# A change to a kernel

A Trainium2 kernel in Tile. Each change is traced through the code before it is run; then its result is given, and at the end why.

## The inputs

From the reference program:

~~~python
kernel_name = 'mk_decoder_preln_d1_seqx_r4_f050b2'
~~~

The reference program's inputs, by name, type and shape:

~~~text
x: float32 [2, 512, 1024]
ctx_4096: float32 [2, 1024, 1024]
L0_attn_w_in: float32 [2568, 1024]
L0_attn_conv_w: float32 [1536, 4]
L0_attn_conv_b: float32 [1536]
L0_attn_A_log: float32 [8]
L0_attn_D: float32 [8]
L0_attn_dt_bias: float32 [8]
L0_attn_w_out: float32 [1024, 1024]
L0_attn_ln1_w: float32 [1024]
L0_attn_ln2_w: float32 [1024]
L0_attn_gate_w: float32 [3584, 1024]
L0_attn_up_w: float32 [3584, 1024]
L0_attn_down_w: float32 [1024, 3584]
L0_xattn_x1_scale: float32 [1]
L0_xattn_x1_zp: float32 [1]
L0_xattn_x2_scale: float32 [1]
L0_xattn_x2_zp: float32 [1]
L0_ffn_w1: float32 [3584, 1024]
L0_ffn_mean_w1: float32 [3584, 1024]
L0_ffn_w2: float32 [1024, 3584]
L0_ffn_mean_w2: float32 [1024, 3584]
L0_ffn_w3: float32 [3584, 1024]
L0_ffn_mean_w3: float32 [3584, 1024]
~~~

## The kernel

This version passes the check below. Parts that the changes do not touch are left out, as marked.

~~~python
from contextlib import ExitStack, nullcontext
import numpy as np
import concourse.bass as bass
import concourse.bacc as bacc
import concourse.tile as tile
from concourse import mybir
from concourse.bass_utils import run_bass_kernel_spmd
from concourse.masks import make_identity
F32 = mybir.dt.float32
BF16 = mybir.dt.bfloat16
AF = mybir.ActivationFunctionType
ALU = mybir.AluOpType
AX = mybir.AxisListType
PSUM = bass.MemoryType.PSUM
P = 128
NB = 2
L = 512
D = 1024
KC = D // P
NT = NB * L // P
TPB = L // P
INTER = 3584
GW = 256
NG = INTER // GW
# ... lines 25 to 33 left out
def decoder(ctx, tc, a, out):
    nc = tc.nc
    const = ctx.enter_context(tc.tile_pool(name="const", bufs=1))
    xpool = ctx.enter_context(tc.tile_pool(name="xres", bufs=1))
    small = ctx.enter_context(tc.tile_pool(name="small", bufs=3))
    acts = ExitStack()
    actp = acts.enter_context(tc.tile_pool(name="actT", bufs=2))
    xr, pairs = [], []
    for t in range(NT):
        if t % 2 == 0:
            pairs.append(xpool.tile([P, 2, D], F32, tag=f"x{t}", name=f"x{t}"))
# ... lines 45 to 98 left out
    def to_feature_major(name, pool, src, dst, t, w=None, tag="tr", split=True):
        c = (t % TPB) * P
        for half in range(2):
# ... lines 102 to 106 left out
            if w is None:
                nc.scalar.copy(d, ps)
            elif half == 0 or not split:
                wb = w[:, half * 4 : half * 4 + 4].unsqueeze(2).to_broadcast([P, 4, P])
# ... lines 111 to 114 left out
    def act_tiles(name):
        return [actp.tile([P, KC, L], F32, tag="act", name=f"{name}{b}") for b in range(NB)]
# ... lines 117 to 148 left out
    def tiles_waited(**kw):
        return tc.tile_pool(reuse_waits="tile", **kw)
    A_SLOT = {1: 0, 2: 1, 4: 2, 5: 3, 6: 4, 7: 5, 3: 6}
    B_SLOT = {1: 0, 2: 1, 3: 2, 5: 3, 6: 4, 7: 5, 4: 6}
    def add(out_, x, y):
        return nc.vector.tensor_tensor(out_, x, y, ALU.add)
    def sub(out_, x, y):
        return nc.vector.tensor_tensor(out_, x, y, ALU.subtract)
    def act_blocks(name, act, tiles):
        b11, b21 = act[0][:, :4, :], act[0][:, 4:, :]
        b12, b22 = act[1][:, :4, :], act[1][:, 4:, :]
        t2, t3, t4 = tiles
        for c in range(TPB):
            cs = slice(c * P, c * P + P)
            sub(t3[:, :, cs], b22[:, :, cs], b12[:, :, cs])
            sub(b12[:, :, cs], b12[:, :, cs], b11[:, :, cs])
            sub(t2[:, :, cs], b22[:, :, cs], b12[:, :, cs])
            sub(t4[:, :, cs], b21[:, :, cs], t2[:, :, cs])
        return {1: b11, 2: b21, 3: b22, 4: t4, 5: b12, 6: t2, 7: t3}
    def weight_blocks(pool, name, w):
        a11, a12 = w[:, :4, :P], w[:, 4:, :P]
        a21, a22 = w[:, :4, P:], w[:, 4:, P:]
        s = pool.tile([P, 3, 4, P], F32, tag="s", name=f"{name}s")
        s2, s3, s4 = (s[:, i, :, :] for i in range(3))
        sub(s3, a11, a21)
        add(a21, a21, a22)
        sub(s2, a21, a11)
        sub(s4, a12, s2)
        return {1: a11, 2: a12, 3: s4, 4: a22, 5: a21, 6: s2, 7: s3}
    psum = ctx.enter_context(tiles_waited(name="bank", bufs=1, space=PSUM))
    def bank(k, name, shape=(P, 512)):
        return psum.tile(list(shape), F32, tag=f"k{k}", name=name)
    class BlockProduct:
        def __init__(self, places, pl, name, A, B, copied=lambda ins: None):
            self.places, self.pl, self.name, self.A, self.B = places, pl, name, A, B
            self.banks = {}
            self.copied = copied
        def mm(self, x, i, onto=False):
            if x not in self.banks:
                self.banks[x] = bank(self.places["abcd".index(x)], f"{self.name}{x}")
            for k in range(4):
                nc.tensor.matmul(
                    self.banks[x], self.A[i][:, k, :], self.B[i][:, k, :],
                    start=not onto and k == 0, stop=k == 3, skip_group_check=onto,
                )
        def t(self, x):
            return self.pl["p1" if x in ("p1", "c11") else "tmp"].tile([P, L], F32, tag="tmp", name=f"{self.name}{x}")
        def begin(self):
            self.mm("a", 1)
            self.p1 = self.t("p1")
            self.copied(nc.scalar.copy(self.p1, self.banks["a"]).ins)
        def c11(self):
            self.mm("a", 2, True)
        def others(self, then=lambda: None):
# ... lines 203 to 205 left out
            add(u2, self.p1, ps["b"])
# ... lines 207 to 209 left out
            add(u3, self.p1, ps["b"])
# ... lines 211 to 214 left out
            self.last = nc.vector.tensor_tensor(u2, u2, ps["c"], ALU.add).ins
            return ps["a"], u2, u3, c22
        def whole(self):
            self.begin()
            return self.others(self.c11)
    def down_blocks(b, t, fix=lambda fn: fn()):
        b12, b11, b21, b22 = (b[:, i, :] for i in range(4))
        t1, t2, t3, t4 = (t[:, i, :] for i in range(4))
        fix(lambda: sub(t3, b22, b12))
        fix(lambda: sub(t1, b12, b11))
        fix(lambda: sub(t2, b22, t1))
        fix(lambda: sub(t4, b21, t2))
    def hidden_blocks(h):
        a11, a12, a22, a21, s2, s3, s4 = (h[:, i, :] for i in range(7))
        on_dve(lambda: sub(s3, a11, a21))
        on_dve(lambda: add(a21, a21, a22))
        on_dve(lambda: sub(s2, a21, a11))
        on_dve(lambda: sub(s4, a12, s2))
    def gate_up(pl, i, after=None):
        with tc.issue_after(after) if after else nullcontext():
            return [load_w(pl[("w", "w1")[i % 2]], "w", a[x][i], f"{x}{i}") for x in ("gate_w", "up_w")]
    traced = nc.cur_bb.bb.instructions
    last = {}
    act_last, dve_last, pe_last = [], [], []
    def ordered(last_, fn):
        with tc.issue_after(last_[0]) if last_ and last_[0] else nullcontext():
# ... lines 241 to 246 left out
    def on_dve(fn):
        return ordered(dve_last, fn)
    def on_pe(fn):
        with tc.issue_after(pe_last[0]) if pe_last and pe_last[0] else nullcontext():
            fn()
        if pe_last:
            pe_last[:] = [last_on(mybir.EngineType.PE)]
    def last_on(engine):
        return next(ins for ins in reversed(traced) if ins.engine == engine)
    def in_turn(*parts):
        for part in parts:
            with tc.issue_after(last["pe"]) if "pe" in last else nullcontext():
                part()
            last["pe"] = last_on(mybir.EngineType.PE)
    POOLS = dict(t8=1, w=2, w1=2, raw=2, ap=1, hp=1, o1=1, o12=2, o67=1, px=2, s23=1, s4=2, y12=1, y67=1, y54=1, ex=1, b4=2, t4=1)
    def open_pools(g, name, names, counts={}, **kw):
        return {x: g.enter_context(tiles_waited(name=f"{name}{x}", bufs=counts.get(x, POOLS[x]), **kw)) for x in names}
    def first_two(name, act, pl, i, gw, uw, banks):
        O = pl["o12" if "o12" in pl else "o1"].tile([P, 2, 2, L], F32, tag="o", name=f"{name}o12_{i}")
        ps = []
        def step(p, x, w):
            if not p:
                ps.append(bank(banks[x], f"{name}a{x}_{i}"))
            def product():
# ... lines 271 to 279 left out
    FFN = (("w1", "mean_w1"), ("w3", "mean_w3"), ("w2", "mean_w2"))
# ... lines 281 to 283 left out
    class SecondDiffs:
        count = 2 * W2_EARLY
        def __init__(self, raw, base, sg):
            self.raw, self.base, self.sg = raw, base, sg
# ... lines 288 to 292 left out
        def load(self, n):
            i, hs = self.halves(n)
            for to, x in ((self.raw, "w2"), (self.base, "mean_w2")):
                nc.sync.dma_start(to[n % 2], a[x][i].rearrange("p a b -> p (a b)")[:, hs])
        def step(self, at):
# ... lines 298 to 300 left out
            if n:
                i, hs = self.halves(n - 1)
                w, v = self.raw[(n - 1) % 2], self.base[(n - 1) % 2]
                sg, c16 = self.sg
                b, k = divmod(n - 1, KC)
                with tc.issue_after(at):
# ... lines 307 to 315 left out
            if n < self.count:
                w = self.raw[n % 2]
# ... lines 318 to 327 left out
    with ExitStack() as m:
        zp = m.enter_context(tiles_waited(name="z", bufs=4))
        rows = m.enter_context(tiles_waited(name="rows", bufs=3))
        scan, proj = ExitStack(), ExitStack()
        right = dict(side="right")
        cp = scan.enter_context(tiles_waited(name="C", bufs=2, **right))
        xb = scan.enter_context(tiles_waited(name="xb", bufs=2, **right))
        wk = scan.enter_context(tiles_waited(name="work", bufs=2, **right))
        dtp = scan.enter_context(tiles_waited(name="dt", bufs=1, **right))
        wa = proj.enter_context(tiles_waited(name="wa", bufs=3))
        sp = proj.enter_context(tiles_waited(name="wsum", bufs=2))
        pl = {
            "p1": proj.enter_context(tiles_waited(name="wp1", bufs=2)),
            "tmp": proj.enter_context(tiles_waited(name="wtmp", bufs=3)),
        }
        turn = [0]
        class trans:
            places = (6, 7)
            @classmethod
            def tile(cls, shape, _, tag, name):
                turn[0] += 1
                return bank(cls.places[turn[0] % len(cls.places)], name, shape)
# ... lines 350 to 372 left out
        def first_turned(t):
            c, h1 = (t % TPB) * P, h1s.pop(t)
            for half in range(2):
# ... lines 376 to 380 left out
                if half == 0:
                    on_dve(lambda: nc.vector.tensor_tensor(d, ps, ln1[:, :4].unsqueeze(2).to_broadcast([P, 4, P]), ALU.mult))
# ... lines 383 to 396 left out
        ws.append(load_win(0, 1))
        ln2, convw, convb, dtb, alog, dskip, quant = load_small()
        ws.append(load_win(0, 2))
        act_last[:] = dve_last[:] = [None]
# ... lines 401 to 409 left out
        def norms(first, n, turned):
            st = first_stats(first)
            for t in range(first, first + n + 2):
                if t < first + n:
                    first_scale(t, st)
                if t + 1 < first + n:
                    st = first_stats(t + 1)
                if t < first + n:
# ... lines 418 to 498 left out
                acc = wk.tile([P, L], F32, tag="tmp", bufs=4, name=f"acc{g}_{i}{j}_{b}")
# ... lines 500 to 514 left out
        def project(g, *tiles):
            for i in tiles:
                w = load_win(g, i)
                A = weight_blocks(sp, f"p{g}{i}", w)
# ... lines 519 to 540 left out
            nc.tensor.matmul(cb, o["B"][:, cols], o["C"][:, :, cols], start=True, stop=True)
# ... lines 542 to 554 left out
                xs = wk.tile([P, HPG, P], F32, tag="tmp", bufs=4, name=f"xs{nm}")
# ... lines 556 to 568 left out
            ys = wk.tile([P, HPG, P], F32, tag="tmp", bufs=4, name=f"ys{nm}")
# ... lines 570 to 587 left out
        proj.close()
        scanned(1)
        scan.close()
        o = m.enter_context(tiles_waited(name="wout", bufs=1))
# ... lines 592 to 596 left out
        s2, t2 = (o.tile([P, 4, 512], F32, tag=x, name=x) for x in ("os2", "ot2"))
        kw = actp.tile([P, KC, L], F32, tag="act", name="kw")
        keep, more = kw[:, :4, :], kw[:, 4:, :]
        (b11, b12), (b21, b22) = wo
        a11, a12, a21, a22 = (got[g][b]["z"] for b, g in ((0, 0), (0, 1), (1, 0), (1, 1)))
        A = {1: a11, 2: a12, 3: s2, 4: a22, 5: a11, 6: s2, 7: a21}
        B = {1: b11, 2: b21, 3: b22, 4: t2, 5: b11, 6: t2, 7: b12}
# ... lines 604 to 615 left out
        def out_tile(p, t, use):
            ps = bank(count[0] % 4, f"op{p}_{t}")
            count[0] += 1
            for k in range(4):
                nc.tensor.matmul(
                    ps, A[p][:, k, t * P : t * P + P], B[p][:, k, :], start=(k == 0), stop=(k == 3)
# ... lines 622 to 630 left out
        def finish(t):
            if t % TPB == 0:
                h2T.append(actp.tile([P, KC, L], F32, tag="act", name=f"h2T{t // TPB}"))
# ... lines 634 to 636 left out
        def turned(t):
            to_feature_major("h2T", trans, h2s.pop(t), h2T[t // TPB], t, ln2, split=False)
        def use1(t, ps):
            nc.scalar.copy(keep[:, t, :], ps)
            into(t, 0, 0, ps)
        def use6(t, ps):
            add(keep[:, t, :], keep[:, t, :], ps)
            add(more[:, t, :], more[:, t, :], ps)
            into(t, 0, 1, keep[:, t, :])
            into(t, 1, 0, more[:, t, :])
            into(t, 1, 1, more[:, t, :])
# ... lines 648 to 656 left out
        sub(b12, b22, b12)
        add(t2, b12, b11)
        tokens(sub, a21, a11, a21)
        out_product(1, use1)
        out_product(7, lambda t, ps: add(more[:, t, :], keep[:, t, :], ps))
        sub(b11, b22, t2)
        tokens(sub, s2, a22, a21)
        tokens(add, a11, s2, a11)
        out_product(2, lambda t, ps: into(t, 0, 0, ps))
        out_product(6, use6)
        sub(t2, b21, t2)
        tokens(sub, s2, a12, s2)
        out_product(5, use5)
        gm = ExitStack()
        mpl = open_pools(gm, "m", ("w", "w1", "s23", "s4", "o1"), side="right")
# ... lines 672 to 680 left out
    H, Q = NG // 2, 256
    def second_level_right(b, t2, t3, t4, fix=lambda fn: fn()):
        b11, b12, b21, b22 = (b[:, :, k : k + 2, c : c + Q] for k in (0, 2) for c in (0, Q))
        fix(lambda: sub(t3, b22, b12))
        fix(lambda: sub(b12, b12, b11))
        fix(lambda: sub(t2, b22, b12))
        fix(lambda: sub(t4, b21, t2))
        return {1: b11, 2: b21, 3: b22, 4: t4, 5: b12, 6: t2, 7: t3}
    def second_level_left(g_, u_, s1, s2, s3, s4, fix=lambda fn: fn()):
        a11, a12, a21, a22 = g_[:, :, :2], g_[:, :, 2:], u_[:, :, :2], u_[:, :, 2:]
        fix(lambda: sub(s3, a11, a21))
        fix(lambda: add(s1, a21, a22))
        fix(lambda: sub(s2, s1, a11))
        fix(lambda: sub(s4, a12, s2))
        return {1: a11, 2: a12, 3: s4, 4: a22, 5: s1, 6: s2, 7: s3}
    def second_level(name, banks, p1, A, B, O, copied=lambda: None, summed=lambda: None, early=False, between=lambda: None):
        ps = {x: bank(k, f"{name}{x}", (P, 2, Q)) for x, k in zip("abcd", banks)}
        def mm(x, i, onto=False):
            for q in range(2):
                for k in range(2):
                    nc.tensor.matmul(
                        ps[x][:, q, :], A[i][:, q, k, :], B[i][q][:, k, :] if isinstance(B[i], tuple) else B[i][:, q, k, :],
                        start=not onto and q == 0 and k == 0, stop=k == 1, skip_group_check=onto or q > 0,
                    )
        c11, u2, u3, c22 = (O[:, :, x, c : c + Q] for x in (0, 1) for c in (0, Q))
        on_pe(lambda: mm("a", 1))
        on_act(lambda: nc.scalar.copy(p1, ps["a"]))
        copied()
        on_pe(lambda: mm("b", 6))
        on_dve(lambda: add(u2, p1, ps["b"]))
        summed()
        on_pe(lambda: mm("c", 5))
        if early:
            on_pe(lambda: mm("a", 2, True))
            on_act(lambda: nc.scalar.copy(c11, ps["a"]))
            on_pe(lambda: mm("b", 7, True))
            on_pe(lambda: mm("d", 4))
        else:
            on_pe(lambda: mm("d", 4))
            on_pe(lambda: mm("b", 7, True))
        on_dve(lambda: add(u3, p1, ps["b"]))
        on_dve(lambda: add(c22, u3, ps["c"]))
        if not early:
            on_pe(lambda: mm("a", 2, True))
            on_act(lambda: nc.scalar.copy(c11, ps["a"]))
        between()
# ... lines 727 to 733 stand in the diff
        dve_last[:] = [None]
        pe_last[:] = [None]
        late = []
        dram = [
# ... lines 738 to 743 stand in the diff
            ex = [x.rearrange("p (b c d) -> p b c d", b=2, c=2) for x in ex]
            B67 = second_level_right(t23, *ex[:3])
            B12 = A54 = None
            B54 = {}
            def outer_left(i, gw, uw, fix=lambda fn: fn()):
                gv, uv = (w[:, :, :P].rearrange("p (q k) c -> p q k c", q=2) for w in (gw, uw))
                more = pl.get("y12_", ())
                y = pl["y12"].tile([P, 3 - len(more), 2, 2, P], F32, tag="y", name=f"{name}y12_{i}")
                return second_level_left(gv, uv, uv[:, :, :2], *(y[:, j] for j in range(3 - len(more))), *more, fix=fix)
            def third_left(i, gw, uw):
                gv, uv = (w[:, :, P:].rearrange("p (q k) c -> p q k c", q=2) for w in (gw, uw))
# ... lines 755 to 763 stand in the diff
                for x, w in (("g", gw), ("u", uw)):
                    a11, a12, a21, a22 = (w[:, k : k + 4, c : c + P] for c in (0, P) for k in (0, 4))
                    two = pl["s23"].tile([P, 2, 4, P], F32, tag=x, name=f"{name}{x}{i}s")
                    four = pl["s4"].tile([P, 4, P], F32, tag=x, bufs=1 if third or x == "g" else 2, name=f"{name}{x}{i}s4")
                    sums_.append((
                        lambda two=two, a11=a11, a21=a21: sub(two[:, 1], a11, a21),
                        lambda a21=a21, a22=a22: add(a21, a21, a22),
                        lambda two=two, a11=a11, a21=a21: sub(two[:, 0], a21, a11),
                    ))
                    fourths.append(lambda four=four, a12=a12, two=two: sub(four, a12, two[:, 0]))
                    s23.append(two)
                    A.append({3: four, 4: a22, 5: a21})
                in_pairs(fix, *sums_)
                fix(fourths.pop())
                if not i:
                    fix(fourths.pop())
                y = pl["y67"].tile([P, 3, 2, 2, P], F32, tag="y", name=f"{name}y67_{i}")
                return A, second_level_left(s23[0], s23[1], s23[1][:, :, :2], *(y[:, j] for j in range(3)), fix=fix67)
            def in_pairs(fix, *parts):
                for step in zip(*parts):
                    for fn in step:
                        fix(fn)
            fourths = []
            def take_fourths():
                while fourths:
                    on_dve(fourths.pop(0))
            coming = [weights(0, None), weights(1, None)]
            w2, stored = [down_weight(0, None)], None
            A, A67 = left(0, *coming[0])
            for i in range(NG):
                last = i == NG - 1
                X, Y = ((0, 1, 2, 3), (4, 5, 6, 7))[:: 1 if i % 2 else -1]
                more = third and i > 1
# ... lines 797 to 802 stand in the diff
                    for j in range(2):
                        def column():
                            for k in range(4):
                                nc.tensor.matmul(
                                    into[x][j], A[j][p][:, k, :], B[p][:, k, :],
                                    start=not onto and k == 0, stop=k == 3, skip_group_check=onto,
# ... lines 809 to 811 left out
                if i in begun:
                    O12 = begun[i]
# ... lines 814 to 816 left out
                elif i < 2:
                    O12, steps = first_two(name, act, pl, i, *coming[0], X)
# ... lines 819 to 822 left out
                            take_fourths()
                        step()
                else:
                    O12 = pl["o12" if "o12" in pl else "o1"].tile([P, 2, 2, L], F32, tag="o", name=f"{name}o12_{i}")
                    p1 = pl["px"].tile([P, 2, Q], F32, tag="p", name=f"{name}p12_{i}")
                    first, second, end = late
# ... lines 829 to 840 stand in the diff
                if i == 0:
# ... lines 842 to 847 stand in the diff
                    nonlocal A54
                    for part in late:
                        part()
                    late.clear()
                    take_fourths()
                    side(on_dve)
# ... lines 854 to 859 stand in the diff
                second_level(f"{name}n{i}", Y, p1, A67, B67, O67, summed=summed67)
                on_dve(lambda: add(O67[:, 0], O12[:, 0], O67[:, 0]))
                def onto(o, u, v, fix=lambda fn: fn().ins):
                    for j in range(2):
                        ins = fix(lambda: add(o[:, j], u[:, j], v[j]))
                    return ins
                turn = on_dve(lambda: add(O67[:, 1], O67[:, 0], O67[:, 1]))
                h = pl["hp"].tile([P, 7, L], F32, tag="h", name=f"{name}h{i}")
                C12, C22, C21 = O67[:, 0], O12[:, 0], O67[:, 1]
                if more:
                    c = one("c", 3)
                elif third:
# ... lines 872 to 882 left out
                coming.pop(0)
                if not last:
                    with tc.issue_after(turn):
                        steps = [], []
                        to = [x.append for x in steps] if third else [lambda fn: fn()] * 2
                        A, A67 = left(i + 1, *coming[0], to[0])
                        if i > 0:
                            A12 = outer_left(i + 1, *coming[0], to[1])
                        in_pairs(on_dve, *(x for x in steps if x))
# ... lines 892 to 915 stand in the diff
                            onto(C12, C12, e, on_dve)
                        else:
                            onto(C22, C21, d, on_dve)
                            onto(C12, C12, d, on_dve)
                            onto(C21, C21, c, on_dve)
                    if i or not third:
# ... lines 922 to 927 stand in the diff
                    on_act(lambda: nc.scalar.activation(o[:, 0], o[:, 0], AF.Silu))
                    with tc.issue_after(turn):
                        nc.vector.tensor_tensor(h[:, slot, :], o[:, 0], o[:, 1], ALU.mult)
                def finished(c=c, O67=O67):
                    onto(O67[:, 0], O67[:, 0], c, on_dve)
                    on_act(lambda: nc.scalar.activation(O67[:, 0, 0], O67[:, 0, 0], AF.Silu))
                def last_product(O67=O67, h=h, last=last):
                    if not last:
# ... lines 936 to 938 left out
                def finished_third(parts=parts, more=more, C12=C12, C22=C22, C21=C21, O12=O12, i=i, next_weights=next_weights, cde=third and not more and (c, d, e)):
                    if not more:
                        c, d, e = cde
                        if i:
                            onto(C12, C12, d, on_dve)
                            onto(C22, C21, d, on_dve)
                            onto(C21, C21, c, on_dve)
                        else:
                            onto(C12, C12, e, on_dve)
                    else:
                        on_dve(lambda: add(C12, C12, O12[:, 0]))
                        on_dve(lambda: add(C22, C22, C21))
                        on_dve(lambda: add(C21, C21, O12[:, 1]))
                    for o, _ in parts:
                        on_act(lambda: nc.scalar.activation(o[:, 0], o[:, 0], AF.Silu))
                    if i:
                        next_weights()
# ... lines 956 to 962 stand in the diff
                    hidden_blocks(h)
                    if last:
# ... lines 965 to 974 stand in the diff
                        product(slot, o)
                    if not last:
                        with tc.issue_after(blocks21):
                            side(lambda fn: fn())
                    late.extend([finished, last_product, put])
                if last:
# ... lines 981 to 997 stand in the diff
                    dr, slot = (dram[0], A_SLOT[p]) if x[0] == "a" else (dram[1], B_SLOT[p])
# ... lines 999 to 1004 stand in the diff
                        nc.sync.dma_start(tl[:, c, :], dr[c][:, slot, col * Q : col * Q + Q])
                a11, b11, b22, a22, a21, b12, a12, b21 = (v[0] for v in raw.values())
                s2, t2 = (ex.tile([P, H, Q], F32, tag=f"{x}e", name=f"{name}{x}{p}e") for x in "hw")
                A = {1: a11, 2: a12, 3: s2, 4: a22, 5: a11, 6: s2, 7: a21}
                B = {1: b11, 2: b21, 3: b22, 4: t2, 5: b11, 6: t2, 7: b12}
                ps = {x: bank(k, f"{name}o{p}{x}", (P, 2, Q)) for x, k in zip("abcde", (0, 2, 1, 6, 4))}
                def mm(x, i, onto=False):
                    for m in range(2):
                        for c in range(H):
                            nc.tensor.matmul(
                                ps[x][:, m, :], A[i][:, c, m * P : (m + 1) * P], B[i][:, c, :],
# ... lines 1016 to 1018 left out
                def t(x):
                    return tmp.tile([P, 2, Q], F32, tag="t", name=f"{name}{p}{x}")
                def use(th, dh, v):
                    def into(i, j, v):
                        d = pairs[2 * i + th][:, :, 512 * j + Q * dh : 512 * j + Q * dh + Q]
                        add(d, d, v)
                    u = keep[:, 2 * th + dh, :, :]
# ... lines 1026 to 1028 left out
                    elif p in (6, 7):
                        add(u, u, v)
                        for ij in ((0, 1),) if p == 6 else ((1, 0), (1, 1)):
                            into(*ij, u)
                    else:
                        for ij in {2: ((0, 0),), 5: ((0, 1), (1, 1)), 3: ((0, 1),), 4: ((1, 0),)}[p]:
                            into(*ij, v)
                def done(th, dh):
# ... lines 1037 to 1060 stand in the diff
                work()
                mm("c", 5)
                add(v, u2, ps["c"])
                if n:
                    mm("a", 2, True)
                use(0, 0, ps["a"])
# ... lines 1067 to 1085 left out
    class Room:
        def __init__(self, *aps):
            self.aps = list(aps)
        def tile(self, shape, dtype, tag, name):
            self.aps.append(self.aps.pop(0))
            return self.aps[-1]
    def spilled(name, after=None):
        xd = tc.dram_tile([P, NT // 2, 2 * D], F32, name=f"{name}xd")
        places = []
        for j in range(NT // 2):
            with tc.issue_after(after) if after else nullcontext():
                nc.sync.dma_start(xd[:, j, :], flat(pairs[j]))
            places.append(flat(xpool.tile([P, 2, D], F32, tag=f"x{2 * j}", name=f"{name}pl{j}")))
# ... lines 1099 to 1106 left out
    g = ExitStack()
    g.enter_context(gm)
    pl = {**mpl, **open_pools(g, "m", ("raw",))}
    pl.update(open_pools(g, "m", ("y12", "ex", "ap", "t8", "hp")))
# ... lines 1111 to 1114 left out
    ex = halves(places[0]) + halves(places[1])
    more = pl["ex"].tile([P, 3, D], F32, tag="ex", name="mex")
    pl["px"] = Room(ex[3][:, : 2 * Q].rearrange("p (a b) -> p a b", a=2))
    pl["o67"] = Room(places[2].rearrange("p (a b c) -> p a b c", a=2, b=2))
    y = places[3].rearrange("p (a b c d) -> p a b c d", a=4, b=2, c=2)
    pl["y67"] = Room(y[:, :3])
    pl["y12_"] = y[:, 3], ex[3][:, 2 * Q :].rearrange("p (a b c) -> p a b c", a=2, b=2)
    def mlp_down(i, after):
        t8 = pl["t8"].tile([P, 8, 512], F32, tag="t8", name=f"down{i}")
        nc.sync.dma_start(t8[:, :4, :], a["down_w"][i])
        return t8[:, :4, :], lambda: t8[:, 4:, :], lambda d: nc.sync.dma_start(d, t8[:, 1:, :])
    class Diffs:
        todo = [(i, j) for i in range(NG) for j in range(3) if j < 2 or i >= W2_EARLY]
        def __init__(self):
            self.raw, self.pool_last, self.n = {}, [None], 0
            self.load(0)
            self.load(1)
        def load(self, n):
            if n < len(self.todo):
                i, j = self.todo[n]
                self.raw[n] = []
                for tag, x in zip(("raw", "base"), FFN[j]):
                    tl = pl["raw"].tile([P, KC * GW], F32, tag=tag, name=f"s{x}{i}")
                    self.raw[n].append(tl)
                    ordered(self.pool_last, lambda: nc.gpsimd.dma_start(tl, flat(a[x][i])))
        def step(self, dve):
# ... lines 1141 to 1143 left out
            w, b = self.raw.pop(self.n)
            dve(lambda: sub(w, w, b))
# ... lines 1146 to 1152 left out
    dram = gates(
        "m", h2T, acts, g, pl, lambda i, after: mlp_weights[i] if i < 2 else gate_up(pl, i, after), mlp_down,
        {0: begun_m}, ex[:3] + tuple(more[:, k, :] for k in range(3)), diffs.step,
    )
    reloaded("m", xd)
    acts = ExitStack()
    x3T = [acts.enter_context(tc.tile_pool(name="x3a", bufs=1, side="right", reuse_waits="tile")).tile([P, KC, L], F32, name="x3T0")]
    turn = [0]
    class psx:
        @staticmethod
        def tile(shape, _, tag, name):
            turn[0] += 1
            return bank((3, 5, 7)[turn[0] % 3], name, shape)
    def bank16(name):
        turn[0] += 1
        return psum.tile([P, KC, P], BF16, tag=f"k{(3, 5, 7)[turn[0] % 3]}", name=name)
    q = ExitStack()
    xp = q.enter_context(tc.tile_pool(name="xp", bufs=1, side="right", reuse_waits="tile"))
    tot = const.tile([P, 3], F32, name="tot")
    coeff = const.tile([P, 3], F32, name="coeff")
    def find_coeff():
        nc.vector.tensor_reduce(tot, sums, AX.X, ALU.add)
# ... lines 1175 to 1179 left out
    class Context:
        def __init__(self, b):
            self.b = b
        def load(self):
# ... lines 1184 to 1188 left out
            self.c1T = xp.tile([P, KC, L], BF16, tag="c1", name=f"c1T{b}")
# ... lines 1190 to 1198 left out
        def codes(self, t):
# ... lines 1200 to 1205 left out
            v = xp.tile([P, D], F32, tag="ra", bufs=2, name=f"q{t}")
            c16 = xp.tile([P, D], BF16, tag="rb", bufs=2, name=f"qc{t}")
# ... lines 1208 to 1221 left out
        def product(self, t):
            c = (t % TPB) * P
            self.sums = getattr(self, "sums", {})
            two = self.sums[t] = small.tile([P, 2], F32, tag="two", bufs=6, name=f"two{t}")
# ... lines 1226 to 1235 left out
        def normed(self, t):
# ... lines 1237 to 1239 left out
            n = xp.tile([P, D], F32, tag="ra", bufs=2, name=f"f{t}")
# ... lines 1241 to 1244 left out
            self.last = nc.scalar.activation(n, xr[t], AF.Identity, bias=nm, scale=r).ins
# ... lines 1246 to 1255 left out
    def complete(t):
        c = contexts[t // TPB]
        if t < 6:
            pending.append(lambda: c.queries(t))
            pending.append(lambda: c.product(t))
        if t < TPB:
            pending.append(lambda: c.normed(t))
        if t == TPB - 1:
            d = contexts[1]
            pending.extend([d.load, lambda: d.column(0), lambda: d.column(1)])
    steps = [0]
    def work():
# ... lines 1268 to 1271 left out
            contexts[0].load()
        if steps[0] in (12, 13):
            contexts[0].column(steps[0] - 12)
        for _ in range(2):
            if pending:
                pending.pop(0)()
# ... lines 1278 to 1285 stand in the diff
            to = pl["b4"].tile([P, 4, 512], F32, tag="b4", name=f"fw2{i}")
        else:
            to = pl[("w", "w1")[i % 2]].tile([P, KC, GW], F32, tag="w", name=f"f{n}{i}")
        dst = flat(to)
        if sign_places:
            src = sign_places[0]
            sign_places.reverse()
            with tc.issue_after(after) if after else nullcontext():
# ... lines 1294 to 1297 left out
        with nullcontext() if sign_places else tc.issue_after(contexts[0].last):
# ... lines 1299 to 1312 left out
    q.close()
    pl.update(open_pools(g, "f", ("hp", "b4", "t4", "y54", "ex"), dict(b4=1)))
    xd, places = spilled("f", loads)
    ex = [y for x in places[:3] for y in halves(x)]
    sign_places.extend(places[3].bitcast(BF16)[:, k : k + KC * GW] for k in (0, KC * GW))
    more = pl["ex"].tile([P, 3, D], F32, tag="ex", name="fex")
    third = [more[:, k].rearrange("p (q b c) -> p q b c", q=2, b=2) for k in range(3)]
    def ffn_weights(i, after):
        return early[i] if i < 2 else [ffn_weight(i, j, after) for j in (0, 1)]
    def ffn_down(i, after):
        b, t = ffn_weight(i, 2, after), []
        def sums_to():
            t.append(pl["t4"].tile([P, 4, 512], F32, tag="t", name=f"fw{i}t"))
            return t[0]
        def store(d):
            nc.sync.dma_start(d[:, :3, :], b[:, 1:, :])
            nc.sync.dma_start(d[:, 3:, :], t[0])
        return b, sums_to, store
    def store(t0, dh):
        j = t0 < TPB
        for cs in [slice(512 * j + Q * dh, 512 * j + Q * dh + Q)] + [slice(512 * (1 - j) + Q * dh, 512 * (1 - j) + Q * dh + Q)]:
            src = pairs[t0 // 2][:, :, cs]
# ... lines 1335 to 1341 stand in the diff
        return w.reshape(NG, GW, KC, P).transpose(0, 3, 2, 1)
    def out_groups(w):
        blocks = w.T.reshape(NG, GS, P, 2, 512).transpose(0, 2, 1, 3, 4).reshape(NG, P, 4, 512)
        return blocks[:, :, [1, 0, 2, 3], :]
    w_in = f["w_in"]
    order = []
    for g in range(GROUPS):
        order += [
# ... lines 1350 to 1354 left out
    laid = {
        "x": f["x"].reshape(NB * L, D),
        "ctx": f["ctx_4096"],
        "w_in": np.concatenate(order).reshape(GROUPS, 5, GW, KC, P).transpose(0, 1, 4, 3, 2),
# ... lines 1359 to 1365 left out
        "w2": out_groups(f["w2"]),
        "mean_w2": out_groups(f["mean_w2"]),
    }
    for n in ("gate_w", "up_w", "w1", "mean_w1", "w3", "mean_w3"):
# ... lines 1370 to 1374 left out
    for n, v in laid.items():
# ... lines 1376 to 1378 left out
    out = nc.dram_tensor("out_x", (NB * L, D), F32, kind="ExternalOutput").ap()
    with tile.TileContext(nc) as tc:
        with ExitStack() as ctx:
            decoder(ctx, tc, args, out)
    r = run_bass_kernel_spmd(nc, [arrays], core_ids=[0])
    return r.results[0]["out_x"].reshape(NB, L, D)
~~~

## The check

Each version is built for the chip and then run in the instruction-level simulator with its race detector on. The run must end, and the outputs must be finite and agree with the reference within bounds. A version can fail by a data race, a semaphore race, a deadlock, NaN or inf, wrong values, a read of memory that it has not written, or a refusal by the build. The simulator fills memory that was never written with NaN and refuses most reads of bytes that still belong to an earlier tile. Tile gives a tile its slot at its first write; tiles of one tag take their slots in the order in which the code first writes them, while other ready work may be reordered; a deadlock over slots is found when the kernel is built. The race detector takes semaphore waits and drains, with what follows from them, as order. Queue order serves between TensorE's matmuls and transposes, except in the row-tile case below; on another engine it does not order a compute instruction's write after an earlier compute instruction's read, whatever the distance. It also counts as data races, when nothing orders them, two engines on one PSUM bank and 32-partition quadrant, reads included; two matmuls from different row tiles of one tiling mode into one bank and quadrant; and two Pool instructions in which different Q7 cores both read or both write the same 16 partitions, the cores being counted from each operand's start partition. A wait on an engine's compute instruction covers its earlier compute instructions. Most reads of SBUF or PSUM bytes last written under another tensor's name are refused, padding included.

## Change 1, to the kernel above

~~~diff
--- before.py
+++ after.py
@@ -727,7 +727,7 @@
         on_dve(lambda: add(u3, u3, ps["d"]))
         on_pe(lambda: mm("c", 3, True))
         on_dve(lambda: add(u2, u2, ps["c"]))
-    gates_end = []
+    rest = []
     def gates(name, act, acts, g, pl, weights, down_weight, begun, ex, side, third=()):
         fix = on_dve if third else lambda fn: fn()
         act_last[:] = [None]
@@ -738,6 +738,7 @@
             [tc.dram_tile([P, 7, 512], F32, name=f"{name}{x}d{i}") for i in range(NG)] for x in ("h", "w")
         ]
         with g:
+            rest.clear()
             t23 = pl["ap"].tile([P, 2, 4, L], F32, tag="t23", name=f"{name}t23")
             t4 = pl["ap"].tile([P, 4, L], F32, tag="t4", name=f"{name}t4")
             B = act_blocks(name, act, (t23[:, 0], t23[:, 1], t4))
@@ -755,9 +756,17 @@
                 y = pl["y54"].tile([P, 3, 2, 2, P], F32, tag="y", name=f"{name}y54_{i}")
                 return second_level_left(gv, uv, uv[:, :, :2], *(y[:, j] for j in range(3)), fix=on_dve)
             def third_right(q):
-                b = second_level_right(B[(5, 4)[q]].unsqueeze(1), *(x[:, q : q + 1] for x in third), fix=on_dve)
-                for j, x in b.items():
-                    B54[j] = (x[:, 0],) + B54.get(j, ())
+                b = B[(5, 4)[q]]
+                b11, b12, b21, b22 = (b[:, k : k + 2, c : c + Q] for k in (0, 2) for c in (0, Q))
+                t2, t3, t4 = (x[:, q] for x in third)
+                on_dve(lambda: sub(t3, b22, b12))
+                on_dve(lambda: add(t2, t3, b11))
+                on_dve(lambda: sub(t4, b21, t2))
+                for j, x in {1: b11, 2: b21, 3: b22, 4: t4, 5: b12, 6: t2, 7: t3}.items():
+                    B54[j] = B54.get(j, ()) + (x,)
+            def third_t1():
+                for j in range(2):
+                    on_dve(lambda: sub(B54[5][j], B54[5][j], B54[1][j]))
             def left(i, gw, uw, fix67=lambda fn: fn()):
                 s23, A = [], []
                 sums_ = []
@@ -797,6 +806,14 @@
                 if more:
                     X, Y, Z = ([(6 + 14 * (i - 2) + o + j) % 8 for j in range(6)] for o in (0, 4, 8))
                     X, Y = X[:4], Y[:4]
+                def down_sums(i=i, last=last):
+                    b, sums_to, store = w2.pop(0)
+                    with nullcontext() if third else tc.issue_after(begin if last else turn):
+                        down_blocks(b, sums_to(), fix)
+                    store(dram[1][i])
+                def next_weights(i=i, last=last):
+                    if not last:
+                        w2.append(down_weight(i + 1, stored))
                 def one(x, p, onto=False, into={}):
                     if not onto:
                         into[x] = [bank(((Z if more else X) + Y)["ccddee".index(x) + j], f"{name}{i}{x}{p}{j}") for j in range(2)]
@@ -829,12 +846,8 @@
                     def summed():
                         second()
                         take_fourths()
-                        if third and i == 2:
-                            third_right(1)
                     second_level(f"{name}m{i}", X, p1, A12, B12, O12, first, summed)
                     end()
-                    if third and i == 2:
-                        third_right(0)
                 if late and i not in begun:
                     begin = last_on(mybir.EngineType.DVE)
                     late.clear()
@@ -842,6 +855,10 @@
                     c, d = (one("c", 4), one("d", 5)) if third else (one("c", 5), one("d", 4))
                 elif third and i == 1:
                     c = one("d", 4)
+                if third and i == 0:
+                    third_right(0)
+                    third_right(1)
+                    down_sums()
                 p1 = pl["px"].tile([P, 2, Q], F32, tag="p", name=f"{name}p67_{i}")
                 O67 = pl["o67"].tile([P, 2, 2, L], F32, tag="o", name=f"{name}o67_{i}")
                 def summed67(i=i, O12=O12):
@@ -854,6 +871,8 @@
                     if i > 1:
                         on_dve(lambda: add(O12[:, 1], O12[:, 0], O12[:, 1]))
                     if third:
+                        if i == 2:
+                            third_t1()
                         if i > 1:
                             A54 = third_left(i, *coming[0])
                         on_act(lambda: nc.scalar.activation(O12[:, 1, 0], O12[:, 1, 0], AF.Silu))
@@ -892,24 +911,17 @@
                 if i == 1:
                     b = act[0].rearrange("p (q k) l -> p q k l", q=2)
                     B12 = second_level_right(b, *ex[3:])
-                def down_sums(i=i, last=last):
-                    b, sums_to, store = w2.pop(0)
-                    with tc.issue_after(begin if last else turn):
-                        down_blocks(b, sums_to(), fix)
-                    store(dram[1][i])
-                def next_weights(i=i, last=last):
-                    if not last:
-                        w2.append(down_weight(i + 1, stored))
                 if not third and i + 2 < NG:
                     coming.append(weights(i + 2, stored))
+                if more and last:
+                    down_sums()
                 if third:
                     on_dve(lambda: nc.vector.tensor_tensor(h[:, 0, :], O12[:, 1, 0], O12[:, 1, 1], ALU.mult))
                 if more and last:
-                    down_sums()
+                    nc.sync.dma_start(dram[0][i][:, 0, :], h[:, 0, :])
                 if more:
                     p1 = pl["px"].tile([P, 2, Q], F32, tag="p", name=f"{name}p54_{i}")
                     second_level(f"{name}r{i}", Z[2:], p1, A54, B54, O12, summed=lambda: onto(C12, C12, c, on_dve), early=True, between=(lambda: None) if last else down_sums)
-                    gates_end[:] = dve_last
                 else:
                     if third:
                         if i:
@@ -922,6 +934,8 @@
                         down_sums()
                 if third and i + 2 < NG:
                     coming.append(weights(i + 2, stored))
+                if third and not i:
+                    next_weights()
                 if not third and not last:
                     w2.append(down_weight(i + 1, stored))
                 def product(slot, o, turn=turn, h=h):
@@ -956,7 +970,7 @@
                 def last_products(parts=parts, h=h):
                     for o, slot in parts:
                         on_dve(lambda: nc.vector.tensor_tensor(h[:, slot, :], o[:, 0], o[:, 1], ALU.mult))
-                def put(i=i, h=h, last=last, down_sums=down_sums, next_weights=next_weights):
+                def put(i=i, h=h, last=last):
                     nonlocal stored
                     if last:
                         nc.sync.dma_start(dram[0][i][:, :3, :], h[:, :3, :])
@@ -965,10 +979,14 @@
                         nc.sync.dma_start(dram[0][i][:, 3:, :], h[:, 3:, :])
                     else:
                         stored = nc.sync.dma_start(dram[0][i], h).ins
-                    if third and not i:
-                        down_sums()
-                        next_weights()
-                if third:
+                if third and last:
+                    def last_stores(i=i, h=h):
+                        nc.sync.dma_start(dram[0][i][:, 1:4, :], h[0][:, 1:4, :])
+                        hidden_blocks(h[0])
+                        nc.sync.dma_start(dram[0][i][:, 4:, :], h[0][:, 4:, :])
+                    hl = []
+                    rest.extend([finished_third, lambda hl=hl: last_products(h=hl[0]), lambda hl=hl: last_stores(h=hl), hl.append])
+                elif third:
                     late.extend([finished_third, last_products, put])
                 else:
                     for slot, o in ((0, O12[:, 1]), (2, C22), (1, C21)):
@@ -981,17 +999,32 @@
                     for part in late:
                         part()
         for x in (dve_last, act_last, pe_last):
-            x.clear()
-        acts.close()
+            if not (third and x is dve_last):
+                x.clear()
+        if not third:
+            acts.close()
         return dram
     def down(name, dram, space, places, finish, work):
         with ExitStack() as g:
-            ex = g.enter_context(tiles_waited(name=f"{name}ex", bufs=1))
-            tmp = g.enter_context(tiles_waited(name=f"{name}ot", bufs=4))
+            op = []
+            def pool(x, bufs=1):
+                return g.enter_context(tiles_waited(name=f"{name}{x}", bufs=bufs))
+            def places_to(n):
+                while len(op) < n:
+                    op.append(pool(f"op{len(op)}"))
+            kept = pool("kp")
+            if rest:
+                places_to(4)
+            ex = pool("ex")
+            if rest:
+                places_to(6)
+            tmp = pool("ot", 4)
             if space:
-                g.enter_context(tiles_waited(name=f"{name}sk", bufs=1)).tile([P, space], F32, name=f"{name}sk")
-            op = [g.enter_context(tiles_waited(name=f"{name}op{j}", bufs=1)) for j in range(12)]
-            keep = ex.tile([P, 4, 2, Q], F32, tag="keep", name=f"{name}keep")
+                pool("sk").tile([P, space], F32, name=f"{name}sk")
+            places_to(12)
+            if rest:
+                rest.pop()(pool("hl").tile([P, 7, L], F32, name=f"{name}hl"))
+            keep = kept.tile([P, 4, 2, Q], F32, tag="keep", name=f"{name}keep")
             for n, p in enumerate((1, 6, 2, 5, 3, 7, 4)):
                 raw = {}
                 for j, x in enumerate(("a11", "b11", "b22", "a22", "a21", "b12", "a12", "b21")):
@@ -999,6 +1032,8 @@
                     k, col = (int(x[2]) - 1, int(x[1]) - 1) if x[0] == "a" else (int(x[1]) - 1, int(x[2]) - 1)
                     raw[x] = (op[places[(8 * n + j) % 12]].tile([P, H, Q], F32, tag="o", name=f"{name}{p}{x}"), dr[k * H : k * H + H], slot, col)
                 order = raw if n else ("a11", "b11", "a21", "b12", "b22", "b21", "a22", "a12")
+                if rest:
+                    order = ("a11", "a21", "b11", "b12", "b22", "b21", "a22", "a12")
                 for x in order:
                     tl, dr, slot, col = raw[x]
                     for c in range(H):
@@ -1037,24 +1072,33 @@
                     if p in (3, 4):
                         finish((p == 4) * TPB + 2 * th, dh)
                 p1, u2, v, c12 = (t(x) for x in ("p1", "u2", "v", "c12"))
-                with tc.issue_after(gates_end[0]) if gates_end and not n else nullcontext():
-                    sub(a21, a11, a21)
-                    sub(b12, b22, b12)
-                    add(t2, b12, b11)
+                on_dve(lambda: sub(a21, a11, a21))
+                on_dve(lambda: sub(b12, b22, b12))
+                rest and rest[0]()
+                on_dve(lambda: add(t2, b12, b11))
+                rest and rest[1]()
                 if n:
                     sub(s2, a22, a21)
                 mm("a", 1)
                 nc.scalar.copy(p1, ps["a"])
-                sub(b11, b22, t2)
                 if n:
+                    sub(b11, b22, t2)
                     add(a11, s2, a11)
                     mm("b", 6)
                 else:
                     mm("e", 7)
-                    sub(s2, a22, a21)
-                    add(a11, s2, a11)
+                    if not rest:
+                        sub(b11, b22, t2)
+                    on_dve(lambda: sub(s2, a22, a21))
+                    if rest:
+                        on_dve(lambda: sub(b11, b22, t2))
+                    on_dve(lambda: add(a11, s2, a11))
                     mm("a", 2, True)
                     mm("b", 6)
+                    if rest:
+                        rest[2]()
+                        rest.clear()
+                        dve_last.clear()
                 add(u2, p1, ps["b"])
                 sub(s2, a12, s2)
                 sub(t2, b21, t2)
@@ -1278,8 +1322,9 @@
     down("m", dram, 512, (0, 1, 2, 6, 3, 4, 7, 5, 8, 9, 10, 11), ready, work)
     loads = [ins for ins in traced if ins.engine == mybir.EngineType.SP][-1]
     x3T.append(acts.enter_context(tiles_waited(name="x3b", bufs=1)).tile([P, KC, L], F32, name="x3T1"))
-    g = ExitStack()
-    pl = open_pools(g, "f", ("o12", "o67", "px", "s23", "s4", "y12", "y67", "ap", "w", "w1"), dict(px=1))
+    g, held = ExitStack(), ExitStack()
+    pl = open_pools(held, "f", ("o12", "o67"))
+    pl |= open_pools(g, "f", ("px", "s23", "s4", "y12", "y67", "ap", "w", "w1"), dict(px=1))
     def ffn_weight(i, j, after=None):
         n, base = FFN[j]
         if n == "w2":
@@ -1335,7 +1380,9 @@
             nc.sync.dma_start(out[t0 * P : (t0 + 2) * P, cs].rearrange("(a p) n -> p a n", p=P), src)
     dram = gates("f", x3T, acts, g, pl, ffn_weights, ffn_down, {0: begun0, 1: begun1}, ex, lambda dve: None, third)
     reloaded("f", xd)
-    down("f", dram, 0, (9, 4, 5, 6, 2, 3, 11, 10, 7, 8, 0, 1), store, lambda: None)
+    down("f", dram, 0, (4, 1, 3, 10, 5, 2, 6, 0, 11, 7, 8, 9), store, lambda: None)
+    held.close()
+    acts.close()
 def kernel(**inputs):
     f = {k.removeprefix("L0_attn_").removeprefix("L0_xattn_").removeprefix("L0_ffn_"): np.asarray(v) for k, v in inputs.items()}
     def in_groups(w):
~~~

### Trace

1. The hunks in order.
 - `gates_end` becomes `rest`, a list cleared on entry to `gates`.
 - `third_right` is rewritten: t2 = t3 + b11, and the in-place `b12 - b11` moves to `third_t1`.
 - `down_sums` and `next_weights` move up in the loop body.
 - `third_right(0)`, `third_right(1)` and `down_sums()` now run at i == 0; `third_t1` runs in `summed67` at i == 2.
 - On the last trip slot 0 of `h` is stored to DRAM early, and with `third` the tail goes into `rest`.
 - `gates` keeps `dve_last` and the activations open when `third` is set.
 - `down` gets pools `kp`, `ex`, `ot`, `hl` and `op0..11` in a new order, plus calls to `rest[0]`, `rest[1]` and `rest[2]`.
 - Pools `o12` and `o67` move to a stack `held`, closed after the last `down`; the places tuple changes.

2. `third_right` algebra. The old code had t2 = b22 - (b12 - b11). The new one has t3 = b22 - b12 and t2 = t3 + b11, the same value. Shapes: `b = B[5]` is [P,4,512], a quarter is [P,2,256], and `x[:, q]` of [P,2,2,256] is [P,2,256]. The call order 0 then 1 with appending gives (q0, q1), as the old reversed order with prepending did. It matches.

3. Does the early `third_right` spoil B[4] or B[5] for the full products? At i == 0 it follows `one("c", 4)` and `one("d", 5)`, and it writes only the `more` tile of `fex`. The quarter b12 is changed by `third_t1` at i == 2, after the printed `c = one("d", 4)` at i == 1. The first matmuls to read `B54` are those of `second_level(...r2...)`, after `summed67`. Tile tracks the write after read. No fault here.

4. `down_sums()` at i == 0 of the f call: `w2` holds `down_weight(0, None)`, so `pop(0)` succeeds. `turn` is not yet bound, but `nullcontext() if third else ...` does not evaluate it. The b4 pool has one buffer: tile 0 is read by the sums and the store, then `next_weights()` later in the same trip first writes tile 1. `stored` is None there, and the printed `if after else nullcontext()` accepts that. No cycle appears.

5. `rest` bookkeeping. On trip 13 it is `[finished_third, products, stores, hl.append]`. In `down`, `rest.pop()(pool("hl").tile([P, 7, L]...))` places the new tile in `hl` and leaves three entries. `rest[0]`, `rest[1]` and `rest[2]` run at n == 0 and then `rest.clear()`. For the m call `rest` is empty, so every branch on it falls to the ordinary path, and `on_dve` with an empty list just calls its function. The bookkeeping is sound.

6. Space in the last `down`. Per partition: `kp` 8192, `ex` 2 x 7168 = 14336, twelve `op` at 7168 = 86016, `ot` 4 x 2048 = 8192, `hl` 14336; together 131072 bytes. Add `o12` 16384, `o67` 8192, x3T 32768 and residual 32768: 221184 bytes.
 The f `gates` phase of the passing version sums, with the same x3T and residual: o12 16384, o67 8192, px 2048, s23 8192, s4 4096, y12 6144, y67 6144, ap 24576, w and w1 32768, hp 14336, b4 8192, t4 8192, y54 6144, ex 12288, giving 157696, plus 65536 = 223232 bytes. The printed new total is below a phase that already builds, const and small being common to both. Both exceed the roughly 208 KiB that the Trainium skill's SBUF page states as usable after a 16 KiB scratch; the lines that would settle the scratch size are left out. The sum gives no growth of the peak.

7. Pool lifetimes. `finished_third` in `down` reads O12 and O67 (through C12, C22, C21), whose pools are in `held`, closed after `down`. The pool `hp`, holding the old `h`, is in `g` and closes at the end of `with g`. Here the products go to a new tile, which is what `hl` is for.

8. Which bytes of the new tile are written? Take trip 13. The line `on_dve(lambda: nc.vector.tensor_tensor(h[:, 0, :], O12[:, 1, 0], O12[:, 1, 1], ALU.mult))` writes slot 0 of the old `hp` tile, and `nc.sync.dma_start(dram[0][i][:, 0, :], h[:, 0, :])` sends it to DRAM. Then `second_level(...r13...)` overwrites O12, so this product cannot be formed again from it. In `down`, `last_products(h=hl[0])` writes `h[:, slot, :]` for the slots in `parts`. The definition of `parts` is left out. The printed use gives C12, C22 and C21, with slots 2 and 1 for the latter two in the sibling branch and slot 0 separately for `O12[:, 1]`. `finished_third` applies Silu to each part, while `O12[:, 1, 0]` already had its Silu in `summed67` and is rewritten by then. So `parts` cannot sensibly supply slot 0.

9. Who reads slot 0 of the new tile? `last_stores` receives `h=hl` and calls `hidden_blocks(h[0])`. There `a11 = h[:, 0, :]`, and the first operation is `sub(s3, a11, a21)`, a VectorE read of slot 0 (2048 bytes per partition). Is there a DMA or copy of slot 0 into `fhl`? `hl.append` only stores the handle, and `last_stores` itself only stores slots 1:4, subtracts and stores 4:. No printed line writes `fhl[:, 0, :]`. Slots 1 to 3 give the tile its place, so the read goes ahead on bytes never written under that name. The region lies among bytes that `gates` pools such as ap, w or hp used, so they hold older tiles' data or the NaN fill.

10. Next place: `nc.sync.dma_start(dram[0][i][:, 1:4, :], h[0][:, 1:4, :])` runs before `add(a21, a21, a22)` changes slot 3, and the later store starts at 4. `A_SLOT[5]` is 3 and wants the sum. The old code stored `:3`, ran `hidden_blocks`, then stored `3:`. DRAM slot 3 of group 13 therefore keeps the plain a21: a second fault, of values, felt only when p = 5 is loaded and compared at the end.

11. DVE order in `down`: a11 and a21 loads precede the `rest[0]` call, and dependencies between O tiles and `fhl` are tracked by Tile. The reordered `sub(b11, b22, t2)` still precedes `mm("b", 6)` users and follows the write of t2. No race is found.

12. Ranking: the read of unwritten `fhl[:, 0, :]` occurs on every schedule, at n == 0 of the last `down`, before any output comparison can expose the slot 3 values. The forecast is a refused read of memory the tile never wrote, with the wrong slot 3 behind it.

Verdict before the run: it reads memory that it has not written, or goes out of bounds (chance of passing: 5 in 100).

### Result

The version read memory that it had not written, or went out of bounds.

~~~text
RuntimeError: Attempt to read data for sbuf tensor fhl_10174 (id: 1047) accessed memory that's potentially conflicting with
  - fy54_13_10010 (line 756, 
~~~

## Trying a fix

Step 9 found it: `fhl_10174` is its `fhl`, and slot 0, unwritten when `hidden_blocks(h[0])` reads it, lies over `fy54_13_10010`, the `y54` tile from line 756. Step 10's slot 3 slip sits in the same function and is mended too.

~~~diff
--- before.py
+++ after.py
@@ -982,7 +982,8 @@
                 if third and last:
                     def last_stores(i=i, h=h):
-                        nc.sync.dma_start(dram[0][i][:, 1:4, :], h[0][:, 1:4, :])
+                        nc.sync.dma_start(dram[0][i][:, 1:3, :], h[0][:, 1:3, :])
+                        nc.sync.dma_start(h[0][:, 0, :], dram[0][i][:, 0, :])
                         hidden_blocks(h[0])
-                        nc.sync.dma_start(dram[0][i][:, 4:, :], h[0][:, 4:, :])
+                        nc.sync.dma_start(dram[0][i][:, 3:, :], h[0][:, 3:, :])
                     hl = []
                     rest.extend([finished_third, lambda hl=hl: last_products(h=hl[0]), lambda hl=hl: last_stores(h=hl), hl.append])
~~~

Slot 0 of group 13 is already in DRAM; loading it back gives `sub(s3, a11, a21)` written bytes, and Tile orders the load after that store. Storing 3: after `hidden_blocks` puts the sum in slot 3, as p = 5 needs. No space is added. The remaining risk is a fault behind the first one, in the new places or in left-out lines such as `parts`, and the extra DMA into a tile that VectorE wrote first. Chance of passing: 85 in 100.

The patched version passed the check.

The pass confirms that a written slot 0 ends the refusal; the patch cures the fault and gives up no part of the change. The version was not run on a chip. The slot 3 hunk was never run alone, so that its old form gave wrong values is reasoned, not shown. The reload could also be issued before `finished_third`, which may overlap it with that work, but the code does not need it there.

## Why change 1 failed

The deciding rule comes from the check: a tile's bytes count as written only under its own name, so storing slot 0 to DRAM from the older `hp` tile does nothing for the new one. Before the change, the product in slot 0 and `hidden_blocks(h)` used one tile, `h`, so every slot that the subtractions read was written there.

A chip would be harmed (not run): the code would subtract leftover bytes as `a11`, and s3, s2 and s4 (slots 5, 4 and 6 in `A_SLOT`) would reach DRAM wrong.

The trace in hindsight. Step 9 decided the case by asking who writes `fhl[:, 0, :]` before `hidden_blocks`. Its list "such as ap, w or hp" named the wrong pools; the bytes of slot 0 were those of a `y54` tile. By the sizes in step 6, `hl` starts 116736 bytes above the start of `kp`, and slot 0 ends at 118784. In `gates`, counted from the same place above `held`, the tile of `y54` spans 114688 to 120832, so it holds the whole of slot 0. It holds slot 1 as well, so the message alone does not tell the two apart; the patched version still reads slot 1 in its `1:3` store and passes, which leaves slot 0.

Step 6's totals of 131072, 221184 and 223232 bytes hold, and a run that reached a read shows that the space fitted. Step 8 rested on the left-out definition of `parts`; the passing run with the reload agrees with it. Step 10's slot 3 fault is absent from the patched version, which stores `1:3` first and `3:` after `hidden_blocks`.

To carry over. When a change moves the tail of a computation from one tile to a new one after part of the old tile was stored early, list each slot that the tail reads and find its writer under the new tile's name. Also check that no early store covers a slot that the tail still updates.
